# A change to a kernel

A Trainium2 kernel in raw Bass. Each change is traced through the code before it is run; then its result is given, and at the end why.

## The inputs

From the reference program:

~~~python
kernel_name = 'mk_adaln_ffn_d1_seqx_r4_560e10'
~~~

The reference program's inputs, by name, type and shape:

~~~text
x: float32 [16, 256, 256]
condB_zX: float32 [16]
condB_zY: float32 [16]
condB_zR: float32 [16]
L0_ffn_ln1_w: float32 [256]
L0_ffn_ln1_b: float32 [256]
L0_ffn_in_proj_w: float32 [768, 256]
L0_ffn_in_proj_b: float32 [768]
L0_ffn_out_proj_w: float32 [256, 256]
L0_ffn_out_proj_b: float32 [256]
L0_ffn_ln2_w: float32 [256]
L0_ffn_ln2_b: float32 [256]
L0_ffn_router_w: float32 [8, 256]
L0_ffn_w1: float32 [8, 256, 512]
L0_ffn_w2: float32 [8, 512, 256]
~~~

## The kernel

This version passes the check below. Parts that the changes do not touch are left out, as marked.

~~~python
from contextlib import ExitStack
import concourse.bass as bass
from concourse import mybir
P = 128
F32 = mybir.dt.float32
F32R = mybir.dt.float32r
BF16 = mybir.dt.bfloat16
I32 = mybir.dt.int32
U32 = mybir.dt.uint32
ALU = mybir.AluOpType
ACT = mybir.ActivationFunctionType
AX = mybir.AxisListType.X
EPS = 1e-5
def adaln_moe_block(nc, x, zX, zY, zR, ln1_w, ln1_b, in_w, in_b, out_w, out_b, ln2_w, ln2_b,
                    router_w, w1, w2, out):
    S, B, H = x.shape
    NH, D = 16, H // 16
# ... lines 18 to 24 stand in the diff
    NPV = 3
    ctx = ExitStack()
    with ctx:
        def sb(name, shape, dt=F32):
            return ctx.enter_context(nc.sbuf_tensor(name, shape, dt))
        def psum(name):
            return ctx.enter_context(nc.psum_tensor(name, [P, 512], F32))
        def sem(name):
            return ctx.enter_context(nc.semaphore(name))
        def pair(name):
# ... lines 35 to 48 stand in the diff
        wqkv = sb("wqkv", [P, HC, 3 * H])
# ... lines 50 to 64 left out
        qk_prod = sb("qk_prod", [P, 2, TP * H])
# ... lines 66 to 68 left out
        x1 = sb("x1", [P, 2, H])
# ... lines 70 to 83 stand in the diff
        xT_hi = sb("xT_hi", [P, HC, P], F32R)
# ... lines 85 to 87 left out
        y = sb("y", [P, 2, H])
# ... lines 89 to 103 stand in the diff
        w1raw = kv[:, 8:16, :]
# ... lines 105 to 107 left out
        gbuf = kv[:, 0:2 * NC, :].rearrange("p (i k) h -> p i k h", k=2)
# ... lines 109 to 135 stand in the diff
        @block.sync
        def _(sp):
            def col(a):
# ... lines 139 to 165 left out
            def stage_w1(e):
                if e >= 2:
                    sp.wait_ge(s["w1_lo_ready"], e - 1)
                sp.dma_start(w1raw[:, 4 * (e % 2):4 * (e % 2) + 4, :].rearrange("p (k u) h -> p k (u h)", k=HC),
                             w1[e].rearrange("(k p) f -> p k f", p=P)).then_inc(w1_staged[e % 2], 16)
            stage_w1(0)
# ... lines 172 to 195 stand in the diff
                if 2 <= g + 3 < E:
                    stage_w1(g + 3)
# ... lines 198 to 206 stand in the diff
                                 w2[e].rearrange("(k p) h -> p k h", p=P)).then_inc(s["w2_in"], 16)
# ... lines 208 to 243 stand in the diff
                if g >= NC:
                    sp.wait_ge(s["out_ready"], g - NC + 1)
                sp.dma_start(x1buf[:, i, :], x1_d[:, g, :]).then_inc(base_in[i], 16)
                sp.dma_start(xbuf[:, i, :], x[p, c * P:(c + 1) * P, :]).then_inc(base_in[i], 16)
            def combine_out(g):
                c, p = half_of(g)
# ... lines 250 to 269 stand in the diff
            for i in range(NC):
# ... lines 271 to 281 stand in the diff
                               pattern=[[-1, P]], channel_multiplier=1).then_inc(s["const_ready"], 1)
            pool.wait_ge(s["z_in"], 16 * 3)
            link(pool.tensor_tensor(alpha[:, 0, :], z[:, 0, :], z[:, 1, :], ALU.add))
            link(pool.tensor_scalar(alpha[:, 0, :], alpha[:, 0, :], -2.0, None, ALU.mult))
            link(pool.tensor_tensor(alpha[:, 0, :], alpha[:, 0, :], z[:, 2, :], ALU.add))
            pool.tensor_scalar(alpha[:, 1, :], z[:, 2, :], -1.0, None, ALU.mult).then_inc(s["alpha_ready"], 1)
            def later_constants():
                link(pool.memset(ones_b[:, :], 1.0))
# ... lines 290 to 297 stand in the diff
                    pool.wait_ge(s["bias_lo_in"], 16)
                pool.wait_ge(s["w1_hi_ready"], e + 1)
                part = slice(e * HC * F, (e + 1) * HC * F)
                pool.tensor_tensor(w1_lo[:, part], w1raw[:, 4 * (e % 2):4 * (e % 2) + 4, :].rearrange("p a h -> p (a h)"),
                                   w1_hi[:, part].bitcast(F32), ALU.subtract).then_inc(s["w1_lo_ready"], 1)
# ... lines 303 to 308 left out
            def diffuse(g):
# ... lines 310 to 314 left out
                pool.tensor_tensor(d, d, xud[:, i, 1, :], ALU.add).then_inc(s["du_ready"], 1)
            def deviation(g, k):
                pool.wait_ge(s[("stats1", "stats2")[k]], g + 1)
# ... lines 318 to 385 stand in the diff
            def flat(t):
# ... lines 387 to 421 left out
            def turned_in(j):
                act.wait_ge(s["x_tr"], j + 1)
                affine(xT, b_x, 1).then_inc(s["xT_sb"], 1)
                act.wait_ge(s["xT_sb"], j + 1)
                act.activation(flat(xT_hi), xT[:, :], ACT.Copy).then_inc(s["xT_hi_sb"], 1)
# ... lines 427 to 432 left out
            def store(j, i):
                act.wait_ge(s["y_sb"], j + 1)
                act.dma_start(ys_d[bass.ds(j * P, P), :], y[:, i, :]).then_inc(y_out[i], 16)
            def result(j):
                act.wait_ge(s["y_ready"], j + 1)
# ... lines 438 to 464 stand in the diff
                act.activation(q[:, g % 2, :], b_qk[:, 0:H], ACT.Copy).then_inc(s["qkv_sb"], 1)
                if p == 8:
                    act.wait_ge(s["w1_lo_ready"], E)
                if p == 0 and g > 0:
                    act.wait_ge(s["sc_ready"], g)
                act.activation(kv[:, p, :], b_qk[:, H:2 * H], ACT.Copy).then_inc(s["qkv_sb"], 1)
# ... lines 471 to 476 stand in the diff
                    if g - 1 >= 1:
                        act.wait_ge(s["o_ready"], g - 1)
                    act.activation(flat(aT), b_at[:, 0:H], ACT.Copy).then_inc(s["aT_sb"], 1)
                if g - 2 >= 0:
# ... lines 481 to 483 left out
                    affine(flat(h2T), b_tr, 1).then_inc(s["h2T_sb"], 1)
                if g == -3:
                    scale(0)
                    setup()
# ... lines 488 to 494 stand in the diff
                    act.activation(pr[:, 0:n], sc[:, 0:n], ACT.Exp, scale=SCALE).then_inc(s["exp_ready"], 1)
                if 0 < g + 3 < G:
                    scale(g + 3)
                if 0 <= g + 1 < G and not early:
# ... lines 499 to 505 stand in the diff
                        act.wait_ge(s["params_in"], 16 * 4)
                    if g + 2 >= 1:
                        act.wait_ge(s["qkv_ready"], g + 2)
# ... lines 509 to 538 stand in the diff
            def tick(ins):
                count[0] += 1
                ins.then_inc(s["dve_chain"], 1)
                return count[0]
            def need(n):
                dve.wait_ge(s["dve_chain"], n)
            def link(ins):
                need(tick(ins))
            def spread(col, n, m):
                return col.rearrange("p (n o) -> p n o", o=1).to_broadcast([P, n, m])
# ... lines 549 to 559 left out
            def low(j):
                dve.wait_ge(s["xT_hi_sb"], j + 1)
                dve.tensor_tensor(xT_lo[:, :, :].rearrange("p k b -> p (k b)"), xT[:, :],
                                  xT_hi[:, :, :].rearrange("p k b -> p (k b)").bitcast(F32), ALU.subtract).then_inc(s["xT_lo_sb"], 1)
            def result(j):
# ... lines 565 to 631 stand in the diff
                    d = du[:, (g + 2) % DU, :]
                    dve.wait_ge(s["du_ready"], g + 3)
                    st = tick(dve.bn_stats(small[:, 48:54], d))
# ... lines 635 to 640 left out
                if 0 <= g < G:
# ... lines 642 to 645 left out
                    made, summed = [], []
# ... lines 647 to 670 left out
                if 0 <= g < G:
                    need(summed[-1])
                    most = tick(dve.tensor_reduce(small[:, 0:NH], scv, AX, ALU.max))
# ... lines 674 to 689 left out
                if 0 <= g < G:
# ... lines 691 to 695 left out
                    def value_products(m):
                        t0, t1 = m * TP, min(T, m * TP + TP)
                        at = PIECES[g] + m
                        if at >= NPV:
                            dve.wait_ge(s["pv_used"], at - NPV + 1)
                        ins = dve.tensor_tensor(pv_prod[:, at % NPV, 0:(t1 - t0) * H].rearrange("p (t n d) -> p t n d", n=NH, d=D),
# ... lines 702 to 715 left out
                    last = value_products(0)
                    for m in range(1, NPIECE[g]):
                        if T - m * TP == 1 and last is not None:
                            add_pairs(m - 1, last)
                            last = None
                        this = value_products(m)
                        if last is not None:
                            add_pairs(m - 1, last)
                        last = this
                    if last is not None:
# ... lines 726 to 757 stand in the diff
            pe.wait_ge(s["const_ready"], 1)
            pe.wait_ge(s["win_in"], 16 * 3)
            for k in range(HC):
                for bank, t0 in (((b_x, b_h), (b_t, b_y))[k][0], 0), (((b_x, b_h), (b_t, b_y))[k][1], 4):
                    for t in range(4):
                        mm = pe.transpose(bank[:, t * P:(t + 1) * P], wraw[:, t0 + t, k * P:(k + 1) * P], ident[:, :])
                    mm.then_inc(s["wT_ready"], 1)
            for k in range(HC):
# ... lines 766 to 772 stand in the diff
                    mm = pe.transpose(b_x[:, k * P:(k + 1) * P], xin[:, i, k * P:(k + 1) * P], ident[:, :])
                mm.then_inc(s["x_tr"], 1)
            def expert(j):
                return pe.value_load(tab[0:1, bass.ds(j, 1)], min_val=0, max_val=E - 1)
# ... lines 777 to 789 left out
            def down(j, e):
# ... lines 791 to 793 left out
                for k in range(FC):
# ... lines 795 to 819 stand in the diff
                if g + 4 < G:
                    pe.wait_ge(s["hT_sb"], g + 5)
# ... lines 822 to 830 stand in the diff
                    if g - 2 >= 1:
                        pe.wait_ge(s["lg_sb"], g - 2)
# ... lines 833 to 843 left out
                if 0 <= g + 1 < G:
# ... lines 845 to 852 left out
                    for bank, a, b in ((b_qk, 0, 2 * H), (b_v, 2 * H, 3 * H)):
                        pe.matmul(bank[:, 0:b - a], ones_r[:, :], bias[:, a:b], start=True, stop=False)
# ... lines 855 to 862 stand in the diff
# ... lines 863 to 868 left out
                if 0 <= g < G:
# ... lines 870 to 872 left out
                    for m in range(NPIECE[g]):
                        at = PIECES[g] + m
                        n = rows_left(g, min(TP, T - m * TP))
                        pe.wait_ge(s["pv_piece"], at + 1)
                        for t in range(n):
                            for k in range(HC):
                                lo = t * H + k * P
                                mm = pe.matmul(b_at[:, k * P:(k + 1) * P], pv_prod[:, at % NPV, lo:lo + P], ident[:, :],
                                               start=(m == 0 and t == 0 and k == 0), stop=(m == NPIECE[g] - 1 and t == n - 1),
                                               skip_group_check=True)
# ... lines 883 to 916 stand in the diff
# ... lines 917 to 930 left out
~~~

## The check

Each version is built for the chip and then run in the instruction-level simulator with its race detector on. The run must end, and the outputs must be finite and agree with the reference within bounds. A version can fail by a data race, a semaphore race, a deadlock, NaN or inf, wrong values, a read of memory that it has not written, or a refusal by the build. The simulator fills memory that was never written with NaN and refuses most reads of bytes that still belong to an earlier tile.

## Change 1, to the kernel above

~~~diff
--- before.py
+++ after.py
@@ -18,7 +18,13 @@
     E, _, F = w1.shape
     HC, FC = H // P, F // P
     G = B // P * S
-    TILES = 2 * S + E - 1
+    ENDS = (12, 24, G)
+    GROUPS = [range(a, b) for a, b in zip((0,) + ENDS, ENDS)]
+    NG = len(GROUPS)
+    GMAX = max(len(r) for r in GROUPS)
+    NTILES = [2 * len(r) + E - 1 for r in GROUPS]
+    FIRST = [sum(NTILES[:r]) for r in range(NG + 1)]
+    ALL = FIRST[NG]
     SCALE = float(D) ** -0.5
     DU = 5
     TP = 4
@@ -35,14 +41,14 @@
             return [sem(f"{name}{i}") for i in range(2)]
         hn2_d = nc.dram_tensor("hn2_d", [P, G, H], F32).ap()
         x1_d = nc.dram_tensor("x1_d", [P, G, H], F32).ap()
-        xs_d = nc.dram_tensor("xs_d", [2 * TILES * P, H], F32).ap()
-        ys_d = nc.dram_tensor("ys_d", [2 * TILES * P, H], F32).ap()
+        xs_d = nc.dram_tensor("xs_d", [ALL * P, H], F32).ap()
+        ys_d = nc.dram_tensor("ys_d", [ALL * P, H], F32).ap()
         ident = sb("ident", [P, P])
         ones_r = sb("ones_r", [2, P], F32R)
         lower = sb("lower", [P, P], BF16)
         ones_b = sb("ones_b", [P, P], BF16)
-        iota_i = sb("iota_i", [P, TILES], I32)
-        iota_t = sb("iota_t", [P, TILES])
+        iota_i = sb("iota_i", [P, max(NTILES)], I32)
+        iota_t = sb("iota_t", [P, max(NTILES)])
         ln = sb("ln", [P, 4, HC])
         z = sb("z", [P, 3, S])
         alpha = sb("alpha", [P, 2, S])
@@ -70,14 +76,16 @@
         small = sb("small", [P, 64])
         mv = sb("mv", [P, 2, 2])
         rstd = sb("rstd", [P, 3])
-        logits = sb("logits", [P, S, E])
+        logits = sb("logits", [P, G, E])
+        gates = sb("gates", [P, G, 2])
         top8 = sb("top8", [P, G, 8])
-        idx8 = sb("idx8", [P, S, 8], U32)
-        idxf = sb("idxf", [P, S, 2])
+        idx8 = sb("idx8", [P, G, 8], U32)
+        idxf = sb("idxf", [P, 2, GMAX])
         smalli = sb("smalli", [P, 8], I32)
-        chosen = sb("chosen", [P, S * E], BF16)
-        slot = sb("slot", [P, 2, G], U32)
-        tab = sb("tab", [P, 2 * TILES], I32)
+        chosen = sb("chosen", [P, GMAX * E], BF16)
+        slot_row = sb("slot_row", [P, 2, G], U32)
+        tab = sb("tab", [P, ALL], I32)
+        zeros = sb("zeros", [P, H])
         rows = sb("rows", [P, 2, H])
         xin = sb("xin", [P, 2, H])
         xT = sb("xT", [P, HC * P])
@@ -89,15 +97,16 @@
         b_tr, b_qk, b_v, b_at, b_x, b_h, b_t, b_y = [psum(n) for n in
             ("b_tr", "b_qk", "b_v", "b_at", "b_x", "b_h", "b_t", "b_y")]
         names = """const_ready params_in z_in win_in bias_in wT_ready wT_sb wr_sb bias_split bias_lo_in alpha_ready
-            w1_hi_ready w1_lo_ready w2_in zero_ready zero_done
+            w1_hi_ready w1_lo_ready w2_in zero_ready
             sums_ready scaled du_ready stats1 stats2 rstd1 rstd2 xhat1 xhat2 hT_ready hT_sb h2T_ready h2T_sb
             qkv_ready qkv_sb sc_ready exp_ready pv_piece pv_used aT_sb o_ready x1_ready lg_ready lg_sb
-            rt_sub rt_exp rt_m rt_cum slots_ready
+            rt_sub rt_exp rt_m rt_cum rt_cum_sb slots_ready
             x_tr xT_sb xT_hi_sb xT_lo_sb h_ready gelu_done hT2_ready hmT_sb y_ready y_sb
             out_ready dve_chain pool_chain""".split()
         s = {n: sem(n) for n in names}
         w1_staged, x_in, x1_stored, hn2_stored, rows_in, scattered, xin_in, y_out = [pair(n) for n in
             ("w1_staged", "x_in", "x1_stored", "hn2_stored", "rows_in", "scattered", "xin_in", "y_out")]
+        zero_done = [sem(f"zero_done{i}") for i in range(NG)]
         NC = 4
         gathered, base_in, stored = [[sem(f"{n}{i}") for i in range(NC)] for n in ("gathered", "base_in", "stored")]
         wraw = kv[:, 0:8, :]
@@ -109,27 +118,37 @@
         x1buf = kv[:, 8:8 + NC, :]
         xbuf = kv[:, 12:12 + NC, :]
         obuf = kv[:, 16:16 + NC, :]
-        rt = qk_prod[:, 0, 0:4 * S * E].rearrange("p (a n) -> p a n", a=4)
         NPIECE = [(g % S) // TP + 1 for g in range(G)]
         PIECES = [sum(NPIECE[:g]) for g in range(G + 1)]
-        ROUTE0 = S + 1
-        SCATTER = {ROUTE0 + 1: range(0, 6), ROUTE0 + 2: range(6, 12), ROUTE0 + 3: range(12, S)}
-        PLACES = {2: (0, 2), 3: (0, 1, 3)}
+        NPLACES = 2 + S // TP
+        ROUTE = {GROUPS[r][-1] + 2: r for r in range(NG - 1)}
+        SCATTER = {}
+        for g, r in ROUTE.items():
+            for i, step in enumerate(GROUPS[r]):
+                SCATTER[g + 1 + i // NPLACES, i % NPLACES] = step
+        PLACES = {0: (), 1: (0,), 2: (0, 2), 3: (0, 1, 3), 4: (0, 1, 3, 4)}
+        COUNTS = dict(zip(range(S, G + 2), [2, 2, 2, 2, 2, 2, 3, 3, 3, 3, 3, 3, 4, 4, 4, 4, 1, 1]))
         SLOTS = {}
         at = -1
-        for g, k in zip(range(ROUTE0 + 4, G), [2, 2, 2, 3, 3, 3, 3, 3, 3, 3]):
+        for g, k in COUNTS.items():
             for place in PLACES[k]:
                 SLOTS[g, place] = at
                 at += 1
-        LEFT = range(at, TILES)
-        NPLACES = 2 + S // TP
+        LEFT = range(at, ALL)
+        TAIL = LEFT[2]
+        COMBINE = FIRST[NG - 1] + 2
+        def group_of(j):
+            return [r for r in range(NG) if j >= FIRST[r]][-1]
         QKV_EARLY = 6
-        ZT = 6
-        ZEROS = [(t, min(ZT, 2 * TILES - t)) for t in range(0, 2 * TILES, ZT)]
+        ZT = 5
+        ZEROS = [(t, min(ZT, FIRST[r + 1] - t), r) for r in range(NG) for t in range(FIRST[r], FIRST[r + 1], ZT)]
         ZERO_FROM = 2
-        W2_FROM = 8
+        W2_FROM = 6
         def rows_left(g, n):
             return n - n // 2 if g >= S else n
+        LOOPS = (ALL - 2 - (TAIL + 2)) // 2
+        def rt(i, n, k=1):
+            return qk_prod[:, 0, i * GMAX * E:(i * GMAX + k * n) * E]
         def half_of(g):
             return g // S, g % S
         block = ctx.enter_context(nc.Block())
@@ -172,24 +191,34 @@
             stage_w1(1)
             sp.wait_ge(s["bias_split"], 2)
             sp.dma_start(bias[1:2, :].bitcast(F32), blo.bitcast(F32)).then_inc(s["bias_lo_in"], 16)
-            def tile_in(j, i, waits=True):
-                if waits:
+            def tile_in(j):
+                if j in FIRST:
+                    for i in range(2):
+                        sp.wait_ge(scattered[i], 32 * len([g for g in range(ENDS[group_of(j)]) if g % 2 == i]))
+                if j >= 2:
                     sp.wait_ge(s["x_tr"], j - 1)
-                sp.dma_start(xin[:, i, :], xs_d[bass.ds(j * P, P), :]).then_inc(xin_in[i], 16)
+                sp.dma_start(xin[:, j % 2, :], xs_d[j * P:(j + 1) * P, :]).then_inc(xin_in[j % 2], 16)
             def rows_back(g):
                 i = g % 2
+                sp.wait_ge(hn2_stored[i], 16 * (g // 2 + 1))
                 if g >= 2:
                     sp.wait_ge(scattered[i], 32 * (g // 2))
                 sp.dma_start(rows[:, i, :], hn2_d[:, g, :]).then_inc(rows_in[i], 16)
-            def slot_at(g, place):
-                t = SLOTS.get((g, place))
-                if t == -1:
-                    for i in range(2):
-                        sp.wait_ge(scattered[i], 16 * S)
-                    tile_in(0, 0, False)
-                    tile_in(1, 1, False)
-                if t is not None and t + 3 < TILES:
-                    tile_in(t + 3, (t + 3) % 2)
+            def slot(j):
+                if j == -1:
+                    tile_in(0)
+                    tile_in(1)
+                if j + 3 < ALL:
+                    tile_in(j + 3)
+            def place(g, n):
+                if (g, n) in SLOTS:
+                    slot(SLOTS[g, n])
+                if (g, n) in SCATTER:
+                    step = SCATTER[g, n]
+                    if step == 0:
+                        rows_back(0)
+                        rows_back(1)
+                    rows_back(step + 2)
             for g in range(-3, G + 2):
                 if 2 <= g + 4 < G:
                     load(g + 4)
@@ -198,9 +227,9 @@
                 if 0 <= g - ZERO_FROM < len(ZEROS):
                     if g == ZERO_FROM:
                         sp.wait_ge(s["zero_ready"], 1)
-                    t, n = ZEROS[g - ZERO_FROM]
+                    t, n, r = ZEROS[g - ZERO_FROM]
                     sp.dma_start(xs_d[t * P:(t + n) * P, :].rearrange("(t p) h -> p t h", p=P),
-                                 rows[:, 0:1, :].to_broadcast([P, n, H])).then_inc(s["zero_done"], 16)
+                                 zeros[:, :].rearrange("p (o h) -> p o h", o=1).to_broadcast([P, n, H])).then_inc(zero_done[r], 16)
                 if 0 <= g - W2_FROM < E:
                     e = g - W2_FROM
                     sp.dma_start(w2_s[:, e * FC * H:(e + 1) * FC * H].rearrange("p (k h) -> p k h", k=FC),
@@ -208,36 +237,17 @@
                 if g - 2 >= 0:
                     sp.wait_ge(s["xhat2"], g - 1)
                     sp.dma_start(hn2_d[:, g - 2, :], hn[:, 1, g % 2, :]).then_inc(hn2_stored[g % 2], 16)
-                slot_at(g, 0)
+                place(g, 0)
                 if 0 <= g - 1 < G:
                     sp.wait_ge(s["x1_ready"], g)
                     sp.dma_start(x1_d[:, g - 1, :], x1[:, (g - 1) % 2, :]).then_inc(x1_stored[(g - 1) % 2], 16)
-                for r in SCATTER.get(g, ()):
-                    if r == 0:
-                        sp.wait_ge(s["zero_done"], 16 * len(ZEROS))
-                        for i in range(2):
-                            sp.wait_ge(hn2_stored[i], 16 * (S // 2))
-                    rows_back(r)
-                for place in range(1, NPLACES):
-                    slot_at(g, place)
-            for i in range(2):
-                sp.wait_ge(hn2_stored[i], 16 * S)
-            later = [t + 3 for t in LEFT if t + 3 < TILES]
-            for j in later[:3]:
-                tile_in(j, j % 2)
-            for r in range(S):
-                rows_back(S + r)
-                if r % 2 == 1 and later[3:]:
-                    j = later.pop(3)
-                    tile_in(j, j % 2)
-            for j in later[3:]:
-                tile_in(j, j % 2)
-            for i in range(2):
-                sp.wait_ge(scattered[i], 32 * S)
-            J = TILES
-            tile_in(J, J % 2)
-            tile_in(J + 1, (J + 1) % 2)
-            tile_in(J + 2, J % 2)
+                for n in range(1, NPLACES):
+                    place(g, n)
+            left = list(LEFT)
+            for step in GROUPS[NG - 1]:
+                if step + 2 < G:
+                    rows_back(step + 2)
+                slot(left.pop(0))
             def combine_in(g):
                 c, p = half_of(g)
                 i = g % NC
@@ -250,20 +260,15 @@
                 sp.wait_ge(s["out_ready"], g + 1)
                 sp.dma_start(out[p, c * P:(c + 1) * P, :], obuf[:, g % NC, :]).then_inc(stored[g % NC], 16)
             for i in range(2):
-                sp.wait_ge(x1_stored[i], 16 * S)
+                sp.wait_ge(x1_stored[i], 16 * (G // 2))
+            while left[0] < COMBINE:
+                slot(left.pop(0))
             sp.wait_ge(s["pv_piece"], PIECES[G])
             for g in range(NC):
                 combine_in(g)
-            for g in range(S):
-                with sp.Fori(0, 1) as n:
-                    for i in range(2):
-                        tile_in(n * 2 + (J + 3 + 2 * g + i), (J + 1 + i) % 2)
-                if g >= 1:
-                    combine_in(g - 1 + NC)
-                    combine_out(g - 1)
-            for t in range(2 * S + 3, TILES):
-                tile_in(J + t, (J + t) % 2)
-            for g in range(S - 1, G):
+            for g in range(G):
+                if left:
+                    slot(left.pop(0))
                 if g + NC < G:
                     combine_in(g + NC)
                 combine_out(g)
@@ -271,11 +276,11 @@
                 sp.wait_ge(stored[i], 16 * (G // NC))
         @block.gpsimd
         def _(pool):
-            n = [0]
+            links = [0]
             def link(ins):
-                n[0] += 1
+                links[0] += 1
                 ins.then_inc(s["pool_chain"], 1)
-                pool.wait_ge(s["pool_chain"], n[0])
+                pool.wait_ge(s["pool_chain"], links[0])
             link(pool.memset(rstd[:, 2:3], -0.5))
             link(pool.memset(ident[:, :], 0.0))
             pool.affine_select(out=ident[:, :], in_=ident[:, :], compare_op=ALU.not_equal, fill=1.0, base=0,
@@ -290,8 +295,8 @@
                 pool.affine_select(out=lower[:, :], in_=ones_b[:, :], compare_op=ALU.is_gt, fill=0.0, base=0,
                                    pattern=[[1, P]], channel_multiplier=-1).then_inc(s["const_ready"], 1)
                 pool.memset(ones_r[:, :].bitcast(F32), 1.0).then_inc(s["const_ready"], 1)
-                pool.memset(rows[:, 0, :], 0.0).then_inc(s["zero_ready"], 1)
-                link(pool.iota(iota_i[:, :], [[1, TILES]], base=0, channel_multiplier=0))
+                pool.memset(zeros[:, :], 0.0).then_inc(s["zero_ready"], 1)
+                link(pool.iota(iota_i[:, :], [[1, max(NTILES)]], base=0, channel_multiplier=0))
                 pool.tensor_copy(iota_t[:, :], iota_i[:, :]).then_inc(s["const_ready"], 1)
             def w1_low(e):
                 if e == E - 1:
@@ -318,68 +323,64 @@
                 link(pool.tensor_scalar(rstd[:, k:k + 1], mv[:, k, 1:2], EPS, None, ALU.add))
                 pool.tensor_tensor(rstd[:, k:k + 1], rstd[:, k:k + 1], rstd[:, 2:3], ALU.pow).then_inc(s[("rstd1", "rstd2")[k]], 1)
             def scatter(g):
+                for r in range(NG):
+                    if g == GROUPS[r][0]:
+                        pool.wait_ge(s["slots_ready"], r + 1)
+                        pool.wait_ge(zero_done[r], 16 * len([t for t in ZEROS if t[2] == r]))
                 pool.wait_ge(rows_in[g % 2], 16 * (g // 2 + 1))
                 for k in range(2):
-                    pool.indirect_dma_start(xs_d, bass.IndirectOffsetOnAxis(ap=slot[:, k, g:g + 1], axis=0),
+                    pool.indirect_dma_start(xs_d, bass.IndirectOffsetOnAxis(ap=slot_row[:, k, g:g + 1], axis=0),
                                             rows[:, g % 2, :], None).then_inc(scattered[g % 2], 16)
             def gather(g):
                 i = g % NC
                 if g >= NC:
                     pool.wait_ge(s["out_ready"], g - NC + 1)
                 for k in range(2):
-                    pool.indirect_dma_start(gbuf[:, i, k, :], None, ys_d[0:(g // S + 1) * TILES * P, :],
-                                            bass.IndirectOffsetOnAxis(ap=slot[:, k, g:g + 1], axis=0)).then_inc(gathered[i], 16)
+                    pool.indirect_dma_start(gbuf[:, i, k, :], None, ys_d[0:FIRST[[r for r in range(NG) if g in GROUPS[r]][0] + 1] * P, :],
+                                            bass.IndirectOffsetOnAxis(ap=slot_row[:, k, g:g + 1], axis=0)).then_inc(gathered[i], 16)
             def low(j):
                 pool.wait_ge(s["xT_hi_sb"], j + 1)
                 pool.tensor_tensor(xT_lo[:, :, :].rearrange("p k b -> p (k b)"), xT[:, :],
                                    xT_hi[:, :, :].rearrange("p k b -> p (k b)").bitcast(F32), ALU.subtract).then_inc(s["xT_lo_sb"], 1)
-            def slot_at(g, place):
-                t = SLOTS.get((g, place))
-                if t == -1:
+            def slot(j):
+                if j == -1:
                     low(0)
-                if t is not None:
-                    low(t + 2)
+                if j + 2 < ALL:
+                    low(j + 2)
+            def place(g, n):
+                if (g, n) in SLOTS:
+                    slot(SLOTS[g, n])
+                if (g, n) in SCATTER:
+                    scatter(SCATTER[g, n])
             for g in range(-3, G + 2):
                 if 0 <= g + 2 < G:
                     deviation(g + 2, 0)
                 if g + 3 < G:
                     neighbours(g + 3)
-                slot_at(g, 0)
+                place(g, 0)
                 if 0 <= g - 1 < G:
                     deviation(g - 1, 1)
-                slot_at(g, 1)
-                slot_at(g, 2)
+                place(g, 1)
+                place(g, 2)
                 if g + 3 < G:
                     diffuse(g + 3)
                 if g == -3:
                     later_constants()
                 if 0 <= g + 1 < E:
                     w1_low(g + 1)
-                if g == ROUTE0 + 1:
-                    pool.wait_ge(s["slots_ready"], 1)
-                    pool.wait_ge(s["zero_done"], 16 * len(ZEROS))
-                for place in range(3, NPLACES):
-                    slot_at(g, place)
-                for r in SCATTER.get(g, ()):
-                    scatter(r)
-            later = [t + 2 for t in LEFT if t + 2 < TILES]
-            for j in later[:3]:
-                low(j)
-            pool.wait_ge(s["slots_ready"], 2)
-            for r in range(S):
-                scatter(S + r)
-                if r % 2 == 1 and later[3:]:
-                    low(later.pop(3))
-            for j in later[3:]:
-                low(j)
-            pool.wait_ge(y_out[0], 16 * ((TILES + 1) // 2))
-            pool.wait_ge(y_out[1], 16 * (TILES // 2))
+                for n in range(3, NPLACES):
+                    place(g, n)
+            for j in LEFT:
+                if j < TAIL:
+                    slot(j)
+            for g in GROUPS[NG - 1]:
+                scatter(g)
             pool.wait_ge(s["pv_piece"], PIECES[G])
-            for g in range(S):
-                gather(g)
-            pool.wait_ge(y_out[0], 16 * TILES)
-            pool.wait_ge(y_out[1], 16 * TILES)
-            for g in range(S, G):
+            for g in range(G):
+                if g in (GROUPS[0][0], GROUPS[NG - 1][0]):
+                    n = FIRST[NG - 1] if g == 0 else ALL
+                    pool.wait_ge(y_out[0], 16 * ((n + 1) // 2))
+                    pool.wait_ge(y_out[1], 16 * (n // 2))
                 gather(g)
         @block.scalar
         def _(act):
@@ -438,27 +439,24 @@
                 if j >= 2:
                     act.wait_ge(y_out[j % 2], 16 * (j // 2))
                 act.activation(y[:, j % 2, :], b_y[:, 0:H], ACT.Copy).then_inc(s["y_sb"], 1)
-            def slot_of(t, c=0):
-                j = c * TILES + t
-                if t == -1:
-                    turned_in(j + 1)
-                if t >= 0:
+            def slot(j):
+                if j == -1:
+                    turned_in(0)
+                else:
                     turned_h(j)
-                if t >= 1 and c == 0:
+                if 0 <= j - 1 < TAIL:
                     result(j - 1)
-                if t + 1 < TILES:
+                if j + 1 < ALL:
                     gelu(j + 1)
-                if t >= 1:
+                if j >= 1:
                     store(j - 1, (j - 1) % 2)
-                if t + 2 < TILES:
+                if j + 2 < ALL:
                     turned_in(j + 2)
-                if t == TILES - 1:
-                    if c == 0:
-                        result(j)
+                if j == ALL - 1:
                     store(j, j % 2)
-            def slot_at(g, place):
-                if (g, place) in SLOTS:
-                    slot_of(SLOTS[g, place])
+            def place(g, n):
+                if (g, n) in SLOTS:
+                    slot(SLOTS[g, n])
             def queries_keys_values(g):
                 p = g % S
                 act.wait_ge(s["qkv_ready"], g + 1)
@@ -471,6 +469,11 @@
                 if p == 0 and g > 0:
                     act.wait_ge(s["pv_piece"], PIECES[g])
                 act.activation(kv[:, S + p, :], b_v[:, 0:H], ACT.Copy).then_inc(s["qkv_sb"], 1)
+            def odds(r):
+                n = len(GROUPS[r])
+                act.wait_ge(s["rt_sub"], r + 1)
+                act.activation(rt(1, n)[:, 0:2 * n], rt(1, n)[:, 0:2 * n], ACT.Exp)
+                act.activation(rt(0, n), rt(0, n), ACT.Exp).then_inc(s["rt_exp"], 1)
             for g in range(-3, G + 2):
                 if 0 <= g - 1 < G:
                     act.wait_ge(s["pv_used"], PIECES[g])
@@ -488,7 +491,7 @@
                 early = g >= 0 and QKV_EARLY <= g % S < S - 1
                 if early:
                     queries_keys_values(g + 1)
-                slot_at(g, 0)
+                place(g, 0)
                 if 0 <= g < G:
                     n = NH * (g % S + 1)
                     act.wait_ge(s["sc_ready"], g + 1)
@@ -499,7 +502,7 @@
                     queries_keys_values(g + 1)
                 if 0 <= g + 2 < E:
                     w1_high(g + 2)
-                slot_at(g, 1)
+                place(g, 1)
                 if 0 <= g + 2 < G:
                     act.wait_ge(s["hT_ready"], g + 3)
                     if g == -2:
@@ -509,30 +512,25 @@
                     affine(flat(hT), b_tr, 0).then_inc(s["hT_sb"], 1)
                 if g - 2 >= 0:
                     act.wait_ge(s["lg_ready"], g - 1)
-                    if (g - 2) == S:
-                        act.wait_ge(s["rt_sub"], 1)
-                    act.activation(logits[:, (g - 2) % S, :], b_tr[:, H:H + E], ACT.Copy).then_inc(s["lg_sb"], 1)
-                for place in range(2, NPLACES):
-                    slot_at(g, place)
-                if g == ROUTE0:
-                    act.wait_ge(s["rt_sub"], 1)
-                    act.activation(rt[:, 0, :], rt[:, 0, :], ACT.Exp).then_inc(s["rt_exp"], 1)
-            act.wait_ge(s["rt_sub"], 2)
-            act.activation(rt[:, 0, :], rt[:, 0, :], ACT.Exp).then_inc(s["rt_exp"], 1)
-            for t in LEFT:
-                slot_of(t)
-            slot_of(-1, 1)
-            slot_of(0, 1)
-            J = TILES
-            with act.Fori(0, (TILES - 3) // 2) as n:
+                    act.activation(logits[:, g - 2, :], b_tr[:, H:H + E], ACT.Copy).then_inc(s["lg_sb"], 1)
+                for n in range(2, NPLACES):
+                    place(g, n)
+                if g in ROUTE:
+                    odds(ROUTE[g])
+            for j in LEFT[:1]:
+                slot(j)
+            odds(NG - 1)
+            for j in range(LEFT[1], TAIL + 2):
+                slot(j)
+            with act.Fori(0, LOOPS) as n:
                 for i in range(2):
-                    j = n * 2 + (J + 1 + i)
+                    j = n * 2 + (TAIL + 2 + i)
                     turned_h(j)
-                    store(j - 1, (J + i) % 2)
                     gelu(j + 1)
+                    store(j - 1, (TAIL + 1 + i) % 2)
                     turned_in(j + 2)
-            slot_of(TILES - 2, 1)
-            slot_of(TILES - 1, 1)
+            for j in range(TAIL + 2 + 2 * LOOPS, ALL):
+                slot(j)
         @block.vector
         def _(dve):
             count = [0]
@@ -565,67 +563,84 @@
                 dve.wait_ge(s["y_ready"], j + 1)
                 dve.wait_ge(y_out[j % 2], 16 * (j // 2))
                 dve.tensor_copy(y[:, j % 2, :], b_y[:, 0:H]).then_inc(s["y_sb"], 1)
-            def slot_of(t):
-                j = TILES + t
-                if t == -1:
-                    low(j + 1)
-                if t + 2 < TILES:
+            def slot(j):
+                if j + 2 < ALL:
                     low(j + 2)
-                if t >= 0:
-                    result(j)
-            def route(c):
-                A, Bv, Cv, Dv = [rt[:, i, :].rearrange("p (g e) -> p g e", e=E) for i in range(4)]
-                col = small[:, 0:S]
-                link(dve.tensor_reduce(col, logits[:, :, :], AX, ALU.max))
-                dve.tensor_tensor(A, logits[:, :, :], spread(col, S, E), ALU.subtract).then_inc(s["rt_sub"], 1)
-                dve.wait_ge(s["rt_exp"], c + 1)
+                result(j)
+            def top(g):
+                dve.wait_ge(s["lg_sb"], g + 1)
+                n = tick(dve.max(top8[:, g, :], logits[:, g, :]))
+                return n, g
+            def top_index(n_g):
+                n, g = n_g
+                need(n)
+                return tick(dve.max_index(idx8[:, g, :], top8[:, g, :], logits[:, g, :]))
+            def route(r, last):
+                g0, n = GROUPS[r][0], len(GROUPS[r])
+                g1 = g0 + n
+                oh = rt(0, n, 2).rearrange("p (k g e) -> p k g e", k=2, e=E)
+                both = rt(2, n, 2)
+                cum, tot, Cv, Dv = [x.rearrange("p (g e) -> p g e", e=E) for x in
+                                    (both[:, 0:n * E], both[:, n * E:2 * n * E], rt(4, n), rt(5, n))]
+                need(last)
+                link(dve.tensor_copy(idxf[:, :, 0:n].rearrange("p k g -> p g k"), idx8[:, g0:g1, 0:2]))
+                io = iota_t[:, 0:E].rearrange("p (o e) -> p o e", o=1).to_broadcast([P, n, E])
+                for k in range(2):
+                    last = dve.tensor_tensor(oh[:, k], io, idxf[:, k, 0:n].rearrange("p (g o) -> p g o", o=1).to_broadcast([P, n, E]),
+                                             ALU.is_equal)
+                link(last)
+                dve.tensor_tensor(chosen[:, 0:n * E].rearrange("p (g e) -> p g e", e=E), oh[:, 0], oh[:, 1],
+                                  ALU.add).then_inc(s["rt_m"], 1)
+                dve.wait_ge(s["rt_cum"], r + 1)
+                dve.tensor_copy(both, b_tr[:, 0:2 * n * E]).then_inc(s["rt_cum_sb"], 1)
+                dve.wait_ge(s["rt_cum_sb"], r + 1)
+                src, dst, step = tot, Cv, 1
+                while step < n:
+                    dve.tensor_copy(dst[:, 0:step, :], src[:, 0:step, :])
+                    link(dve.tensor_tensor(dst[:, step:n, :], src[:, step:n, :], src[:, 0:n - step, :], ALU.add))
+                    src, dst, step = dst, (Dv if dst is Cv else Cv), 2 * step
+                ones, nt, endt, first = [small[:, 8 * i:8 * i + 8] for i in range(4)]
+                nti = smalli[:, 0:8]
+                link(dve.tensor_scalar(nti, src[:, n - 1, :], float(P - 1), None, ALU.add))
+                dve.memset(ones, 1.0)
+                last = tick(dve.tensor_scalar(nti, nti, 7, None, ALU.arith_shift_right))
+                link(dve.tensor_tensor(dst, src, tot, ALU.subtract))
+                dve.tensor_copy(nt, nti)
+                link(dve.tensor_tensor(dst, dst, cum, ALU.add))
+                link(dve.tensor_tensor_scan(endt, ones, nt, 0.0, ALU.mult, ALU.add))
+                tiles = NTILES[r]
+                tt = qk_prod[:, 1, 0:tiles * E].rearrange("p (t e) -> p t e", e=E)
+                te = qk_prod[:, 1, tiles * E:tiles * (E + 1)]
+                last = tick(dve.tensor_tensor(first, endt, nt, ALU.subtract))
+                made = tick(dve.tensor_tensor(tt, spread(iota_t[:, 0:tiles], tiles, E),
+                                              endt.rearrange("p (o e) -> p o e", o=1).to_broadcast([P, tiles, E]), ALU.is_ge))
+                need(last)
+                last = tick(dve.tensor_scalar(first, first, float(P), float(FIRST[r] * P), ALU.mult, ALU.add))
+                need(made)
+                made = tick(dve.tensor_reduce(te, tt, AX, ALU.add))
+                need(last)
+                last = tick(dve.tensor_tensor(dst, dst, first.rearrange("p (o e) -> p o e", o=1).to_broadcast([P, n, E]), ALU.add))
+                need(made)
+                made = tick(dve.tensor_scalar(te, te, float(E - 1), None, ALU.min))
+                need(last)
+                for k in range(2):
+                    last = tick(dve.tensor_tensor(oh[:, k], oh[:, k], dst, ALU.mult))
+                need(made)
+                dve.tensor_copy(tab[:, FIRST[r]:FIRST[r + 1]], te)
+                need(last)
+                link(dve.tensor_reduce(idxf[:, :, 0:n], oh, AX, ALU.add))
+                dve.tensor_copy(slot_row[:, :, g0:g1], idxf[:, :, 0:n]).then_inc(s["slots_ready"], 1)
+                lg, most = logits[:, g0:g1, :], top8[:, g0:g1, 0:1]
+                A = rt(0, n).rearrange("p (g e) -> p g e", e=E)
+                g2 = rt(1, n)[:, 0:2 * n].rearrange("p (g k) -> p g k", k=2)
+                col = rt(5, n)[:, 0:n]
+                dve.wait_ge(s["slots_ready"], r + 1)
+                dve.tensor_tensor(g2, top8[:, g0:g1, 0:2], most.to_broadcast([P, n, 2]), ALU.subtract)
+                dve.tensor_tensor(A, lg, most.to_broadcast([P, n, E]), ALU.subtract).then_inc(s["rt_sub"], 1)
+                dve.wait_ge(s["rt_exp"], r + 1)
                 link(dve.tensor_reduce(col, A, AX, ALU.add))
                 link(dve.reciprocal(col, col))
-                link(dve.tensor_tensor(A, A, spread(col, S, E), ALU.mult))
-                for g in range(S):
-                    last = dve.max(top8[:, c * S + g, :], A[:, g, :])
-                link(last)
-                for g in range(S):
-                    last = dve.max_index(idx8[:, g, :], top8[:, c * S + g, :], A[:, g, :])
-                link(last)
-                link(dve.tensor_copy(idxf[:, :, :], idx8[:, :, 0:2]))
-                io = iota_t[:, 0:E].rearrange("p (o e) -> p o e", o=1).to_broadcast([P, S, E])
-                for k, oh in ((0, A), (1, Bv)):
-                    last = dve.tensor_tensor(oh, io, idxf[:, :, k:k + 1].to_broadcast([P, S, E]), ALU.is_equal)
-                link(last)
-                dve.tensor_tensor(chosen[:, :].rearrange("p (g e) -> p g e", e=E), A, Bv, ALU.add).then_inc(s["rt_m"], 1)
-                dve.wait_ge(s["rt_cum"], c + 1)
-                bank = (b_x, b_tr)[c]
-                cum, tot = [bank[:, i * S * E:(i + 1) * S * E].rearrange("p (g e) -> p g e", e=E) for i in range(2)]
-                link(dve.tensor_copy(Cv, tot))
-                src, dst, step = Cv, Dv, 1
-                while step < S:
-                    dve.tensor_copy(dst[:, 0:step, :], src[:, 0:step, :])
-                    link(dve.tensor_tensor(dst[:, step:S, :], src[:, step:S, :], src[:, 0:S - step, :], ALU.add))
-                    src, dst, step = dst, src, 2 * step
-                ones, nt, endt, first = [small[:, 8 * i:8 * i + 8] for i in range(4)]
-                nti = smalli[:, 0:8]
-                link(dve.tensor_scalar(nti, src[:, S - 1, :], float(P - 1), None, ALU.add))
-                link(dve.tensor_scalar(nti, nti, 7, None, ALU.arith_shift_right))
-                dve.memset(ones, 1.0)
-                link(dve.tensor_copy(nt, nti))
-                link(dve.tensor_tensor_scan(endt, ones, nt, 0.0, ALU.mult, ALU.add))
-                link(dve.tensor_tensor(first, endt, nt, ALU.subtract))
-                link(dve.tensor_scalar(first, first, float(P), float(c * TILES * P), ALU.mult, ALU.add))
-                link(dve.tensor_tensor(dst, src, tot, ALU.subtract))
-                link(dve.tensor_tensor(dst, dst, cum, ALU.add))
-                link(dve.tensor_tensor(dst, dst, first.rearrange("p (o e) -> p o e", o=1).to_broadcast([P, S, E]), ALU.add))
-                for k, oh in ((0, A), (1, Bv)):
-                    link(dve.tensor_tensor(oh, oh, dst, ALU.mult))
-                    link(dve.tensor_reduce(idxf[:, :, k], oh, AX, ALU.add))
-                    link(dve.tensor_copy(slot[:, k, c * S:(c + 1) * S], idxf[:, :, k]))
-                tt = qk_prod[:, 1, 0:TILES * E].rearrange("p (t e) -> p t e", e=E)
-                te = qk_prod[:, 1, TILES * E:TILES * (E + 1)]
-                link(dve.tensor_tensor(tt, spread(iota_t[:, :], TILES, E),
-                                       endt.rearrange("p (o e) -> p o e", o=1).to_broadcast([P, TILES, E]), ALU.is_ge))
-                link(dve.tensor_reduce(te, tt, AX, ALU.add))
-                link(dve.tensor_scalar(te, te, float(E - 1), None, ALU.min))
-                dve.tensor_copy(tab[:, c * TILES:(c + 1) * TILES], te).then_inc(s["slots_ready"], 1)
+                link(dve.tensor_tensor(gates[:, g0:g1, :], g2, spread(col, n, 2), ALU.mult))
             for g in range(-3, G + 2):
                 T = g % S + 1
                 if 0 <= g + 2 < G:
@@ -726,32 +741,34 @@
                         add_pairs(NPIECE[g] - 1, last)
                 if 0 <= g - 1 < G:
                     unit(x1[:, (g - 1) % 2, :], g - 1, 1)
-                if g == ROUTE0:
-                    dve.wait_ge(s["const_ready"], 4)
-                    dve.wait_ge(s["lg_sb"], S)
-                    route(0)
-            dve.wait_ge(s["lg_sb"], G)
-            route(1)
-            slot_of(-1)
-            slot_of(0)
+                if 0 <= g - 2 < G:
+                    last = top_index(top(g - 2))
+                if g in ROUTE:
+                    if ROUTE[g] == 0:
+                        dve.wait_ge(s["const_ready"], 4)
+                    route(ROUTE[g], last)
+            route(NG - 1, last)
             def combine(g):
                 i = g % NC
                 dve.wait_ge(base_in[i], 32 * (g // NC + 1))
                 link(dve.tensor_tensor(x1buf[:, i, :], x1buf[:, i, :], xbuf[:, i, :], ALU.add))
                 dve.wait_ge(gathered[i], 32 * (g // NC + 1))
-                link(dve.scalar_tensor_tensor(out=x1buf[:, i, :], in0=gbuf[:, i, 0, :], scalar=top8[:, g, 0:1],
+                link(dve.scalar_tensor_tensor(out=x1buf[:, i, :], in0=gbuf[:, i, 0, :], scalar=gates[:, g, 0:1],
                                               in1=x1buf[:, i, :], op0=ALU.mult, op1=ALU.add))
                 if g >= NC:
                     dve.wait_ge(stored[i], 16 * (g // NC))
-                dve.scalar_tensor_tensor(out=obuf[:, i, :], in0=gbuf[:, i, 1, :], scalar=top8[:, g, 1:2],
+                dve.scalar_tensor_tensor(out=obuf[:, i, :], in0=gbuf[:, i, 1, :], scalar=gates[:, g, 1:2],
                                          in1=x1buf[:, i, :], op0=ALU.mult, op1=ALU.add).then_inc(s["out_ready"], 1)
-            for g in range(S):
-                for t in range(2 * g + 1, 2 * g + 3):
-                    slot_of(t)
-                combine(g)
-            for t in range(2 * S + 1, TILES):
-                slot_of(t)
-            for g in range(S, G):
+            left = list(range(TAIL, ALL))
+            while left[0] < COMBINE:
+                slot(left.pop(0))
+            for g in range(G):
+                if g < GROUPS[NG - 1][0]:
+                    while left and left[0] <= COMBINE + g:
+                        slot(left.pop(0))
+                else:
+                    while left:
+                        slot(left.pop(0))
                 combine(g)
         @block.tensor
         def _(pe):
@@ -766,7 +783,7 @@
                 mm = pe.transpose(b_at[:, k * E:(k + 1) * E], wrraw[:, k * P:(k + 1) * P], ident[0:E, 0:E])
             mm.then_inc(s["wT_ready"], 1)
             def turn_in(j, i, loads):
-                pe.wait_ge(xin_in[i], 16 * loads)
+                pe.wait_ge(xin_in[i], loads * 16)
                 if not (isinstance(j, int) and j == 0):
                     pe.wait_ge(s["xT_sb"], j)
                 for k in range(HC):
@@ -795,25 +812,26 @@
                     mm = pe.matmul(b_y[:, 0:H], hmT[:, k * P:(k + 1) * P], w2_s[:, bass.ds(e * (FC * H) + k * H, H)],
                                    start=(k == 0), stop=(k == FC - 1))
                 mm.then_inc(s["y_ready"], 1)
-            def slot_of(t, c=0):
-                j = c * TILES + t
-                if t == -1:
-                    pe.wait_ge(s["slots_ready"], c + 1)
-                    if c == 0:
-                        pe.wait_ge(s["w1_lo_ready"], E)
-                        pe.wait_ge(s["w2_in"], 16 * E)
-                    turn_in(j + 1, (j + 1) % 2, (j + 1) // 2 + 1)
-                if t + 1 < TILES:
-                    e_next = expert(j + 1)
-                if t >= 0:
+            def next_expert(j):
+                if j in FIRST:
+                    pe.wait_ge(s["slots_ready"], group_of(j) + 1)
+                return expert(j)
+            def slot(j):
+                if j == -1:
+                    pe.wait_ge(s["w1_lo_ready"], E)
+                    pe.wait_ge(s["w2_in"], 16 * E)
+                    turn_in(0, 0, 1)
+                if j + 1 < ALL:
+                    e_next = next_expert(j + 1)
+                if j >= 0:
                     turn_h(j)
-                if t + 1 < TILES:
+                if j + 1 < ALL:
                     up(j + 1, e_next)
-                if t >= 0:
+                if j >= 0:
                     e = expert(j)
-                if t + 2 < TILES:
+                if j + 2 < ALL:
                     turn_in(j + 2, (j + 2) % 2, (j + 2) // 2 + 1)
-                if t >= 0:
+                if j >= 0:
                     down(j, e)
             def router(g):
                 pe.wait_ge(s["h2T_sb"], g + 1)
@@ -822,9 +840,15 @@
                 for k in range(HC):
                     mm = pe.matmul(b_tr[:, H:H + E], h2T[:, k, :], wr[:, k * E:(k + 1) * E], start=(k == 0), stop=(k == HC - 1))
                 mm.then_inc(s["lg_ready"], 1)
-            def slot_at(g, place):
-                if (g, place) in SLOTS:
-                    slot_of(SLOTS[g, place])
+            def place(g, n):
+                if (g, n) in SLOTS:
+                    slot(SLOTS[g, n])
+            def count_tokens(r):
+                n = len(GROUPS[r])
+                pe.wait_ge(s["rt_m"], r + 1)
+                pe.matmul(b_tr[:, 0:n * E], lower[:, :], chosen[:, 0:n * E], start=True, stop=True)
+                pe.matmul(b_tr[:, n * E:2 * n * E], ones_b[:, :], chosen[:, 0:n * E], start=True, stop=True).then_inc(s["rt_cum"], 1)
+                pe.wait_ge(s["rt_cum_sb"], r + 1)
             for g in range(-2, G + 2):
                 if g - 2 >= 0:
                     pe.wait_ge(s["xhat2"], g - 1)
@@ -855,8 +879,8 @@
                         for k in range(HC):
                             mm = pe.matmul(bank[:, 0:b - a], hT[:, k, :], wqkv[:, k, a:b], start=False, stop=(k == HC - 1))
                     mm.then_inc(s["qkv_ready"], 1)
-                slot_at(g, 0)
-                slot_at(g, 1)
+                place(g, 0)
+                place(g, 1)
                 if 0 <= g + 2 < G:
                     pe.wait_ge(s["xhat1"], g + 3)
                     if g - 2 >= 0:
@@ -883,34 +907,26 @@
                         mm.then_inc(s["pv_used"], 1)
                         if m == 0 and g - 2 >= 0:
                             router(g - 2)
-                        slot_at(g, 2 + m)
+                        place(g, 2 + m)
                 if g - 2 >= 0 and g >= G:
                     router(g - 2)
-                if g == ROUTE0:
-                    pe.wait_ge(s["rt_m"], 1)
-                    pe.matmul(b_x[:, 0:S * E], lower[:, :], chosen[:, :], start=True, stop=True)
-                    pe.matmul(b_x[:, S * E:2 * S * E], ones_b[:, :], chosen[:, :], start=True, stop=True).then_inc(s["rt_cum"], 1)
-            for t in LEFT[:2]:
-                slot_of(t)
-            pe.wait_ge(s["rt_m"], 2)
-            pe.matmul(b_tr[:, 0:S * E], lower[:, :], chosen[:, :], start=True, stop=True)
-            pe.matmul(b_tr[:, S * E:2 * S * E], ones_b[:, :], chosen[:, :], start=True, stop=True).then_inc(s["rt_cum"], 1)
-            for t in LEFT[2:]:
-                slot_of(t)
-            slot_of(-1, 1)
-            slot_of(0, 1)
-            J = TILES
-            with pe.Fori(0, (TILES - 3) // 2) as n:
+                if g in ROUTE:
+                    count_tokens(ROUTE[g])
+            slot(LEFT[0])
+            count_tokens(NG - 1)
+            for j in range(LEFT[1], TAIL + 2):
+                slot(j)
+            with pe.Fori(0, LOOPS) as n:
                 for i in range(2):
-                    j = n * 2 + (J + 1 + i)
+                    j = n * 2 + (TAIL + 2 + i)
                     e_next = expert(j + 1)
                     turn_h(j)
                     up(j + 1, e_next)
                     e = expert(j)
-                    turn_in(j + 2, (J + 1 + i) % 2, n + ((J + 3 + i) // 2 + 1))
+                    turn_in(j + 2, (TAIL + i) % 2, n + ((TAIL + 4 + i) // 2 + 1))
                     down(j, e)
-            slot_of(TILES - 2, 1)
-            slot_of(TILES - 1, 1)
+            for j in range(TAIL + 2 + 2 * LOOPS, ALL):
+                slot(j)
 _INS = ["x", "condB_zX", "condB_zY", "condB_zR", "L0_ffn_ln1_w", "L0_ffn_ln1_b", "L0_ffn_in_proj_w",
         "L0_ffn_in_proj_b", "L0_ffn_out_proj_w", "L0_ffn_out_proj_b", "L0_ffn_ln2_w", "L0_ffn_ln2_b",
         "L0_ffn_router_w", "L0_ffn_w1", "L0_ffn_w2"]
~~~

### Trace

1. The diff, in order.
- Constants: `TILES` gives way to `GROUPS`, `NTILES`, `FIRST`, `ALL`.
- Memory: `xs_d`/`ys_d` are resized; `zeros`, `gates` are new; `slot` is renamed `slot_row`; `logits` and `idx8` span G; `idxf`, `chosen`, `tab`, iota are resized.
- Semaphores: `rt_cum_sb` and a list `zero_done` are new.
- Schedule: `rt` becomes a function; `ROUTE`, `SCATTER`, `PLACES`, `COUNTS`, `SLOTS`, `LEFT`, `TAIL`, `COMBINE`, `LOOPS` are changed or new.
- sync: `tile_in` waits on `scattered` at group starts, `rows_back` waits on `hn2_stored`, `place` merges slots and row loads, and the tail changes.
- gpsimd: `scatter` waits per group, `gather` and `low` are re-placed.
- scalar: `slot`, `odds`, logits over G, loop with `LOOPS`.
- vector: `top`, `top_index`, new `route`, `combine` with `gates`.
- tensor: `next_expert`, `count_tokens` in `b_tr`, new loop.

2. Sizes. `HC` is 2 (the pairs in the weight transposes are indexed by k up to 1), so H=256. The 8-wide `endt` broadcast to `[P, tiles, E]` gives E=8. The old code routed two halves, so G=2S; `G // NC` stores per semaphore must cover G, so S is even. `COUNTS` zips `range(S, G + 2)`, S+2 values, with 18 counts, which fits S=16, G=32. Groups have 12, 12 and 8 steps. `NTILES` = 31, 31, 23; `FIRST` = 0, 31, 62, 85; `ALL` = 85.

3. Slot table. Six counts of 2 cover g=16..21: slots -1..10. Six counts of 3 cover g=22..27: 22 has 11,12,13; 23 has 14..16; 24 has 17..19; 25 has 20..22; 26 has 23..25; 27 has 26,27,28 at places 0,1,3. Four counts of 4 give 29..44 at g=28..31, then 45 and 46. `LEFT` is 47..84, `TAIL` is 49, `COMBINE` is 64, and `LOOPS` = (83-51)//2 = 16, so the loop covers 51..82 and 83, 84 follow.

4. Scatter table. `ROUTE` = {13: 0, 25: 1}. With `NPLACES` = 6, steps 0..5 sit at g=14, 6..11 at g=15, 12..17 at g=26, 18..23 at g=27. Step 21 is at (27,3), 22 at (27,4), 23 at (27,5).

5. Operand extents. `rt(5, n)` ends at 5*96+96 = 576 of `TP * H` = 1024 floats. `tt` and `te` use 31*9 = 279 floats of `qk_prod[:, 1]`. `count_tokens` writes 2*96 = 192 fp32 columns of `b_tr`, inside one bank. SBUF growth is about 1 KiB for `zeros`, 512 B each for `logits` and `idx8`, 256 B for `gates`; the total cannot be formed from the printed lines.

6. Does `count_tokens(0)` overwrite `b_tr` while ScalarE reads it? It waits on `rt_m`, which follows `top(11)` and its `lg_sb` ≥ 12. ScalarE writes that increment after `affine(flat(hT), b_tr, 0)` of the same trip. VectorE copies the counts with `.then_inc(s["rt_cum_sb"], 1)`, and TensorE waits for it before going on. Bank use is closed by those waits; the Trainium skill asks for such guarding by bank and quadrant.

7. Route dependencies on VectorE. `chosen` reads `oh` after `link(last)`; `nt` is copied after a link that follows the shift, and the scan comes after another link. The Trainium skill says the pipeline drain alone does not make a same-engine read safe, so each pair needs a wait or an explicit drain: here the links, the `need` calls and waits such as `dve.wait_ge(s["rt_exp"], r + 1)` supply them. `odds` does the two exponentials on disjoint ranges, with the signal on the second, and ScalarE is strict FIFO. No fault found here.

8. First group at sync. At (14,0) `rows_back(0)`, `rows_back(1)`, `rows_back(2)` run. The third waits `scattered[0]` ≥ 32, met by `scatter(0)` on gpsimd, which needs `slots_ready` ≥ 1 from VectorE at g=13 and `rows_in[0]` ≥ 16. At (15,5), step 11 gives `rows_back(13)`, needing `hn2_stored[1]` ≥ 112; hn2 of step 13 is stored at g=15 before `place(g, 0)`. At (16,0) slot -1 calls `tile_in(0)`, which waits 32*6 = 192 on each `scattered`; steps 0..11 all had their rows loaded by then. The first group closes.

9. Second group: is `tile_in(31)` issued after the row loads it depends on? `slot(j)` does `tile_in(j + 3)`, so slot 28 at (27,3) issues tile 31. Since 31 is in `FIRST`, `group_of(31)` = 1 and `ENDS[1]` = 24. Each wait is `32 * len(...)` over the 12 even or 12 odd steps below 24: `scattered[0]` ≥ 384 and `scattered[1]` ≥ 384.

10. Which rows has sync loaded by then? `place` is:
`if (g, n) in SLOTS: slot(SLOTS[g, n])`
then `if (g, n) in SCATTER: ... rows_back(step + 2)`.
At g=27, place 0 (step 18) loads 20, place 1 loads 21, place 2 (step 20) loads 22. At place 3 the slot comes first and the `rows_back(21 + 2)` after it. So at the wait, `rows_back(23)` has not been issued.

11. Can `scattered[1]` reach 384 anyway? Its only increments are the two indirect transfers in `scatter(g)` for odd g, 32 per step. Steps 1, 3, ..., 21 are 11 steps and give 352. `scatter(23)` first does `pool.wait_ge(rows_in[1], 16 * 12)`. `rows_in[1]` rises only in `rows_back` for odd steps: 1..21 give 11 increments, 176, short of 192. The twelfth is `rows_back(23)`, behind sync's own wait. Sync waits for gpsimd, and gpsimd, at (27,5), waits for sync. No other queue loads `rows` or increments either semaphore.

12. Is the offset perhaps saved by rows running two ahead? That head start covers steps up to 22 only; a slot at place 3 needs step 23. The wait on `scattered[0]` can be met: 22's rows are loaded and gpsimd may reach (27,4). Only the odd semaphore is short, by one step, on every schedule.

13. Remaining places, briefly. `tile_in(62)` comes from slot 59, after the tail has issued `rows_back` up to 31 alongside slots 47..54, so that boundary closes. `turn_in` in the loop for j=51 waits n + (53 // 2 + 1) = 27 loads on semaphore 1; `TAIL + 4 + 0` = 53 agrees. Gates, expert ids and gather bounds match the group indices.

14. Weighing. No earlier certain fault appears. The cycle at g=27 is independent of timing: sync stops in `tile_in(31)` on `scattered[1]` ≥ 384 while at most 352 can arrive. The forecast is a deadlock. The remaining uncertainty lies in the undisplayed SBUF total and a race missed before g=27.

Verdict before the run: it deadlocks (chance of passing: 4 in 100).

### Result

The version deadlocked.

~~~text
DeadlockException: Deadlock detected!
simulate(): machine quiescent with 10 timeline(s) still parked — deadlock:
  Core 0: PL waits for SP, SP waits for PL.
  The program has branches, so an instruction said to be still to come may never run.
  Core 0: PL is stuck at I-1696 (RegisterMove, just before kernel.py:332): rows_in1 (Sem167) is 176 and must be >= 192. SP I-507 (DMACopy, kernel.py:206) would add 16, but comes 3 instructions after I-503, where SP is stuck; 4 more instructions would add to it.
  Core 0: SP is stuck at I-503 (EventSemaphore, just before kernel.py:200): scattered1 (Sem169) is 352 and must be >= 384. PL I-1697 (DMACopy, kernel.py:332) would add 16, but comes 1 instruction after I-1696, where PL is stuck; 9 more instructions would add to it.
  Core 0: DVE is stuck at I-5245 (EventSemaphore, just before kernel.py:556): rstd1 (Sem120) is 30 and must be >= 31. PL I-1704 (TensorTensor, kernel.py:324) would add 1, but comes 5 instructions after I-1696, where PL is stuck; 1 more instruction would add to it.
  Core 0: PE is stuck at I-9539 (EventSemaphore, just before kernel.py:790): xin_in1 (Sem171) is 240 and must be >= 256. SP I-504 (DMACopy, 
~~~

## Trying a fix

Steps 10 and 11 hold: SP's scattered1 352 of 384 and PL's rows_in1 176 of 192 close the circle, so row loads must precede tile 31. The tail needs the opposite order: `rows_back(26)` needs `scatter(24)`, behind PL's `low(50)`, which needs tile 50, issued afterwards by `slot(47)`.

~~~diff
--- before.py
+++ after.py
@@ -212,6 +212,4 @@
                     tile_in(j + 3)
             def place(g, n):
-                if (g, n) in SLOTS:
-                    slot(SLOTS[g, n])
                 if (g, n) in SCATTER:
                     step = SCATTER[g, n]
@@ -220,4 +218,6 @@
                         rows_back(1)
                     rows_back(step + 2)
+                if (g, n) in SLOTS:
+                    slot(SLOTS[g, n])
             for g in range(-3, G + 2):
                 if 2 <= g + 4 < G:
@@ -246,7 +246,7 @@
             left = list(LEFT)
             for step in GROUPS[NG - 1]:
+                slot(left.pop(0))
                 if step + 2 < G:
                     rows_back(step + 2)
-                slot(left.pop(0))
             def combine_in(g):
                 c, p = half_of(g)
~~~

At (27,3) row load 23 needs only `scatter(21)`, whose preceding `low(30)` uses tile 30, issued at place 1. Then `scatter(23)` can supply 384. In the tail, tile 50 now precedes row load 26, so PL passes `low(50)`. Both orders keep every wait and every total. The new risk is a row load delaying a tile that PL needs first, but each tile runs one slot ahead of `low`. Left-out lines or a hidden race remain possible. Chance of passing: 82 in 100.

The patched version passed the check.

The run confirms that both orders together pass; it was not run on a chip, and neither hunk was tested alone. The patch cures the fault. At the six places of g=26 and g=27 that hold both, the tile load now comes after the row load. "needs only `scatter(21)`" is false: `rows_back(23)` also waits for `hn2_stored[1]` ≥ 192, which the store at g=25 supplies.

## Why change 1 failed

A queue cannot pass a wait whose increment depends on its own later instruction. The rule comes from the code and the message. Before the change, all `rows_back` calls of a half preceded the wait on `scattered` for its first tile, and `later[:3]` put three tile loads ahead of the tail's row loads. A chip would hang too; the Trainium skill lists unsatisfiable waits as a cause of hangs.

The trace in hindsight. Steps 9 to 11 decided it and hold. Step 12's reading that the odd semaphore alone is short fits as well.

Step 13 is false where it says "after the tail has issued `rows_back` up to 31": by the code, the tail as printed could not get past `rows_back(26)`. This second deadlock was missed; the first one hid it, so no run showed it. The patched version issues each tail slot before its row load. The doubt about SBUF space is settled as far as the build goes, since the program was built and simulated.

To carry over. When work on two queues is re-ordered, follow each wait to the instructions that make its increments, and on to the waits in front of those instructions. None of them may rest on an instruction that the waiting queue issues later. Check this in the loop and again at the tail, where the two queues order their work differently.
